# A change to a kernel

A Trainium2 kernel in raw Bass. Each change is traced through the code before it is run; then its result is given, and at the end why.

## The inputs

From the reference program:

~~~python
kernel_name = 'mk_flamingo_gated_d1_seqx_r4_d9e327'
~~~

The reference program's inputs, by name, type and shape:

~~~text
x: float32 [16, 512, 256]
ctx_512: float32 [16, 64, 128]
g_xattn: float32 [1]
g_ffn: float32 [1]
L0_xattn_Wk: float32 [256, 256]
L0_xattn_bk: float32 [256]
L0_xattn_Wq: float32 [256, 256]
L0_xattn_bq: float32 [256]
L0_xattn_Wv: float32 [256, 256]
L0_xattn_bv: float32 [256]
L0_xattn_Wck: float32 [128, 256]
L0_xattn_bck: float32 [256]
L0_xattn_Wcq: float32 [256, 256]
L0_xattn_bcq: float32 [256]
L0_xattn_Wcv: float32 [128, 256]
L0_xattn_bcv: float32 [256]
L0_xattn_Wp: float32 [256, 256]
L0_xattn_bp: float32 [256]
L0_ffn_router_w: float32 [256, 16]
L0_ffn_router_bias: float32 [16]
L0_ffn_expert_gate_w: float32 [15, 256, 128]
L0_ffn_expert_up_w: float32 [15, 256, 128]
L0_ffn_expert_down_w: float32 [15, 128, 256]
L0_ffn_conv_w: float32 [128, 256, 3]
L0_ffn_shared_up_w: float32 [256, 128]
L0_ffn_shared_down_w: float32 [128, 256]
~~~

## The kernel

This version passes the check below. Parts that the changes do not touch are left out, as marked.

~~~python
from contextlib import ExitStack
import concourse.bass as bass
from concourse import mybir
ALU = mybir.AluOpType
ACT = mybir.ActivationFunctionType
F32 = mybir.dt.float32
BF16 = mybir.dt.bfloat16
I32 = mybir.dt.int32
U32 = mybir.dt.uint32
AX = mybir.AxisListType.X
P = 128
HEAD_GROUP = 4
BIG = 1.0e30
EPS = 1e-5
PARTS = {
# ... lines 16 to 18 left out
class Events:
# ... lines 20 to 23 left out
    def start(self, kind, b):
        n = {k: len(self.names(k)) for k in PARTS}
# ... lines 26 to 35 left out
    def slot(self, kind, name, ring):
        before = self.start(kind, 1) - self.credit
        return (before + self.names(kind).index(name)) % ring
ROUTE_UNITS = {(0, 8): ("rT", 0), (0, 9): ("rT", 1), (0, 10): ("rT", 2), (0, 11): ("rT", 3), (0, 13): ("rl",), (1, 4): ("rk",)}
ROUTE_STEPS = {(0, 0): "stats", (0, 1): "aggregate", (0, 6): "normalise", (0, 14): "max", (0, 15): "shift", (0, 18): "sum",
               (0, 19): "invert", (0, 20): "probs", (0, 21): "top", (0, 22): "index", (1, 0): "as float",
# ... lines 42 to 44 left out
def attention_phase(nc, x, ctx, g_xattn, W, x1s, g_ffn, router_w, router_bias, xn_rows, lists, keep):
    B, T, C = x.shape
    TC, CC = ctx.shape[1:]
    H, D = 16, C // 16
    E, N = router_w.shape[1], B * T
    KC, QT = C // P, T // P
# ... lines 51 to 57 left out
    GROUP = [("X", 0), ("X", 1), ("A", 0), ("B", 0), ("A", 1), ("B", 1), ("C", 0),
             ("A", 2), ("B", 2), ("A", 3), ("B", 3), ("C", 2)]
# ... lines 60 to 68 left out
    def scalar_units(kind):
        prev, cur, nxt = PARTS[kind]
# ... lines 71 to 79 left out
    def slots(c, name, work, prev):
        out = []
        for k in range(SM_MID):
            if work:
                out.append(name + (k,))
            if prev and (c, k) in ROUTE_UNITS:
                out.append(ROUTE_UNITS[c, k])
        return out
    def vector_units(kind):
        prev, cur, nxt = PARTS[kind]
# ... lines 90 to 92 left out
        if prev:
# ... lines 94 to 96 left out
        if prev:
            out += [("yT", k) for k in range(KC)] + [("wp", t) for t in range(QT)]
        out += slots(0, ("sm", 1), cur, prev)
# ... lines 100 to 106 left out
        out += slots(1, ("sm", 0), nxt, prev)
# ... lines 108 to 112 left out
    def of_current(names):
        return lambda kind: names if PARTS[kind][1] else []
    def of_next(names):
        return lambda kind: names if PARTS[kind][2] else []
    LB = B - 1
# ... lines 118 to 121 left out
    YADD = Events(lambda kind: ([(1, 1)] if PARTS[kind][0] else []) + ([(0, 0), (0, 1), (1, 0)] if PARTS[kind][1] else []),
# ... lines 123 to 128 left out
    with ExitStack() as st:
        def sb(name, shape, dt=F32):
            return st.enter_context(nc.sbuf_tensor(name, shape, dt))
# ... lines 132 to 164 left out
        vst = sb("vst", [P, QT, KC, HU, 32])
        vcst = sb("vcst", [P, KC, HU // 2, 64])
        nmax = [sb(f"nmax{c}", [P, QT, HU, 2]) for c in range(KC)]
        mres = sb("mres", [P, QT, HU * 2])
        mparts = sb("mparts", [P, QT, 3, HU * 2], BF16)
        mT = [sb(f"mT{c}", [3 * HU * 2, T], BF16) for c in range(KC)]
        pt = [sb(f"pt{g}", [P, 10, 512]) for g in range(2)]
        ct = [sb(f"ct{g}", [P, 2, 512]) for g in range(2)]
        usum = {(w, g): sb(f"usum_{w}{g}", [P, T]) for w in ("x", "s") for g in range(2)}
        recip = {w: sb(f"recip_{w}", [P, QT, HEAD_GROUP]) for w in ("x", "s")}
        y = sb("y", [P, QT, H, D])
        yc = [sb(f"yc{g}", [P, QT, HEAD_GROUP, D]) for g in range(2)]
        yT = sb("yT", [P, KC, T])
        xr = sb("xr", [P, QT, C])
        xn2 = sb("xn2", [P, QT, C])
        xT2 = sb("xT2", [P, KC, T])
        stats2, mv2, rstd2 = sb("stats2", [P, QT, 6]), sb("mv2", [P, QT, 2]), sb("rstd2", [P, QT])
        wr, rb, gate2 = sb("router_w", [P, KC, E]), sb("router_b", [P, QT, E]), sb("gate2", [P, 1])
        before, ones = sb("before", [P, P], BF16), sb("ones", [P, P], BF16)
        NFILL = lists.shape[0] // P
        zeros = sb("zeros", [P, NFILL], I32)
        iota_i, iota = sb("iota_i", [P, QT, E], I32), sb("iota", [P, QT, E])
        tok_i, tok = sb("tok_i", [P, QT], I32), sb("tok", [P, QT])
        logit, prob = sb("logit", [P, QT, E]), sb("prob", [P, QT, E])
        m4, z4, s4 = sb("m4", [P, QT]), sb("z4", [P, QT]), sb("s4", [P, QT])
        top, topi = sb("top", [P, QT, 8]), sb("topi", [P, QT, 8], U32)
        topf, w2, wid2 = sb("topf", [P, QT, 2]), sb("w2", [P, QT, 2]), sb("wid2", [P, QT, 2])
        hot = [sb(f"hot{k}", [P, QT, E]) for k in range(2)]
        both = sb("both", [P, QT, E], BF16)
        place = sb("place", [P, QT, E])
        slotf = sb("slotf", [P, 2, QT])
        slot = sb("slot", [P, 2 * QT], U32)
        tokens = sb("tokens", [P, QT], I32)
        running = sb("running", [P, E])
        raw = {n: pt[0][:, i, :].rearrange("p (k c) -> p k c", k=KC) for i, n in enumerate(("q", "cq", "k"))}
        raw_ck = pt[0][:, 3, 0:C]
        passed = sem("passed")
        weights_in = sem("weights_in")
        setup_pool = sem("setup_pool")
        setup_vec = sem("setup_vec")
        setup_pe = sem("setup_pe")
        gate_ready = sem("gate_ready")
        scalar_filled = sem("scalar_filled")
        scalar_drained = sem("scalar_drained")
        vector_filled = sem("vector_filled")
        vector_drained = sem("vector_drained")
        pv_filled = sem("pv_filled")
        pv_drained = sem("pv_drained")
        norm_step = sem("norm_step")
        masked = sem("masked")
        y_added = sem("y_added")
        split_done = sem("split_done")
        h_ready = sem("h_ready")
        r_ready = sem("r_ready")
        m_ready = sem("m_ready")
        msplit_done = sem("msplit_done")
        msplit_step = sem("msplit_step")
        x_in = sem("x_in")
        ctx_in = sem("ctx_in")
        xr_in = sem("xr_in")
        xres_ready = sem("xres_ready")
        stats_ready = sem("stats_ready")
        mv_ready = sem("mv_ready")
        rstd_step = sem("rstd_step")
# ... lines 229 to 235 left out
        route_loaded, route_pool, route_vec = sem("route_loaded"), sem("route_pool"), sem("route_vec")
        gate2_ready, lists_zeroed = sem("gate2_ready"), sem("lists_zeroed")
# ... lines 238 to 240 left out
        hot_ready, slot_ready, scattered = sem("hot_ready"), sem("slot_ready"), sem("scattered")
# ... lines 242 to 244 left out
        def over_batches(eng, body):
            body("pro", 0)
            body("first", 0)
            with eng.Fori(1, B - 1) as b:
                body("mid", b)
            body("last", B - 1)
            body("post", B)
        @block.sync
        def _(sp):
# ... lines 254 to 308 left out
            sp.wait_ge(route_vec, 1)
            sp.dma_start(lists.rearrange("(p n) a -> p (n a)", p=P), zeros[:, :]).then_inc(lists_zeroed, 16)
            def body(kind, b, two_ahead=True):
                prev, cur, nxt = PARTS[kind]
# ... lines 313 to 319 left out
                if prev:
# ... lines 321 to 325 left out
                if prev:
# ... lines 327 to 331 left out
                if prev:
# ... lines 333 to 341 left out
            with sp.Fori(1, B - 2) as b:
                body("mid", b)
            body("mid", B - 2, two_ahead=False)
            body("last", B - 1)
            body("post", B)
        @block.gpsimd
        def _(pool):
            pool.memset(half[:, :], -0.5).then_inc(setup_pool, 1)
            pool.memset(ident[:, :], 0.0).then_inc(setup_pool, 1)
            pool.memset(tri[:, :, :], 0.0).then_inc(setup_pool, 1)
            pool.wait_ge(setup_pool, 3)
            pool.affine_select(out=ident[:, :], in_=ident[:, :], compare_op=ALU.not_equal, fill=1.0, base=0,
                               pattern=[[-1, P]], channel_multiplier=1).then_inc(setup_pool, 1)
            pool.affine_select(out=tri[:, :, :], in_=tri[:, :, :], compare_op=ALU.is_ge, fill=-BIG, base=0,
                               pattern=[[0, 4], [-1, P]], channel_multiplier=1).then_inc(setup_pool, 1)
            pool.wait_ge(setup_pool, 5)
            pool.tensor_copy(ident_b[:, :], ident[:, :]).then_inc(setup_pool, 1)
            pool.memset(vst[:, :, :, :, :], 0.0).then_inc(setup_pool, 1)
            pool.memset(vcst[:, :, :, :], 0.0).then_inc(setup_pool, 1)
            for c in range(KC):
                pool.wait_ge(setup_pool, 8 + c)
                pool.memset(stack[c][96:128, :, K0:ALLC], 1.0).then_inc(setup_pool, 1)
            pool.wait_ge(setup_pool, 10)
            pool.memset(vst[:, :, :, :, D:D + 1], 1.0).then_inc(setup_pool, 1)
            pool.memset(vcst[0:TC, :, :, D:D + 1], 1.0).then_inc(setup_pool, 1)
            pool.wait_ge(setup_pool, 12)
            pool.memset(vcst[TC:P, :, :, 32 + D:33 + D], 1.0).then_inc(setup_pool, 1)
            pool.wait_ge(setup_pool, 13)
            pool.memset(before[:, :], 1.0).then_inc(route_pool, 1)
            pool.memset(ones[:, :], 1.0).then_inc(route_pool, 1)
            pool.iota(iota_i[:, :, :], pattern=[[0, QT], [1, E]], base=0, channel_multiplier=0).then_inc(route_pool, 1)
            pool.iota(tok_i[:, :], pattern=[[P, QT]], base=0, channel_multiplier=1).then_inc(route_pool, 1)
            pool.iota(keep["starts"][:, :], pattern=[[N, E]], base=0, channel_multiplier=0,
                      allow_small_or_imprecise_dtypes=True).then_inc(route_pool, 1)
# ... lines 376 to 381 stand in the diff
                pool.tensor_scalar(rstd2[:, :], mv2[:, :, 1], EPS, None, ALU.add).then_inc(rstd2_step, 1)
                pool.wait_ge(rstd2_step, b)
                pool.tensor_tensor(rstd2[:, :], rstd2[:, :], half[:, :], ALU.pow).then_inc(rstd2_ready, 1)
            def scatter(b, i):
# ... lines 386 to 392 stand in the diff
            def rstd_of(kind, b):
                n = LN.upto(kind, b, 0)
                pool.wait_ge(mv_ready, n)
                pool.sem_inc(passed, 1)
                pool.tensor_scalar(rstd[:, :], mv[:, :, 1], EPS, None, ALU.add).then_inc(rstd_step, 1)
                pool.wait_ge(rstd_step, n)
                pool.tensor_tensor(rstd[:, :], rstd[:, :], half[:, :], ALU.pow).then_inc(rstd_ready, 1)
            def split_max(kind, b, c):
                n = MSPLIT.upto(kind, b, c)
                pool.wait_ge(vector_drained, VU.start(kind, b) if c == 0 else VU.upto(kind, b, ("sm", 1, NSM - 1)))
                if c == 1:
                    pool.wait_ge(vector_filled, VU.upto(kind, b, ("mT", 0)))
                pool.sem_inc(passed, 1)
                src = nmax[c][:, :, :, :].rearrange("p q h s -> p q (h s)")
                h, m, l = (mparts[:, :, i, :] for i in range(3))
                pool.tensor_copy(h, src).then_inc(msplit_step, 1)
                pool.wait_ge(msplit_step, 3 * n - 2)
                pool.tensor_tensor(mres[:, :, :], src, h, ALU.subtract).then_inc(msplit_step, 1)
                pool.wait_ge(msplit_step, 3 * n - 1)
                pool.sem_inc(passed, 1)
                pool.tensor_copy(m, mres[:, :, :]).then_inc(msplit_step, 1)
                pool.wait_ge(msplit_step, 3 * n)
                pool.tensor_tensor(l, mres[:, :, :], m, ALU.subtract).then_inc(msplit_done, 1)
            def residual_of(kind, b, c, part):
                n = SPLIT.upto(kind, b, c)
                if part == 0:
                    pool.wait_ge(h_ready, n)
                    pool.tensor_tensor(q32[:, :], q32[:, :], parts[:, 0, :], ALU.subtract).then_inc(r_ready, 1)
                else:
                    pool.wait_ge(m_ready, n)
# ... lines 423 to 430 stand in the diff
                    pool.wait_ge(scalar_drained, SU.upto(kind, b, ("st", c, len(GROUP) * g + k)))
                    pool.sem_inc(passed, 1)
                    if name[0] == "A":
                        v, pat = pt[g][:, s, 0:P], [[1, P]]
                    else:
                        step = {"B": 3 * P, "C": 2 * P}[name[0]]
                        v = pt[g][:, s, 0:512].rearrange("p (a k) -> p a k", k=P)[:, 0:4:step // P, :]
                        pat = [[0, 2], [1, P]]
                    pool.affine_select(out=v, in_=v, compare_op=ALU.is_ge, fill=0.0, base=0, pattern=pat,
                                       channel_multiplier=-1).then_inc(masked, 1)
            def add_cross(kind, b, c, g):
                pool.wait_ge(vector_drained, VU.upto(kind, b, ("tU", c, g, "s")))
                h = HU * c + HEAD_GROUP * g
                dst = y[:, :, h:h + HEAD_GROUP, :]
                pool.tensor_tensor(dst, dst, yc[g][:, :, :, :], ALU.add).then_inc(y_added, 1)
            def body(kind, b):
                prev, cur, nxt = PARTS[kind]
                for c in range(KC):
                    if cur:
                        split_max(kind, b, c)
                    if nxt and c == 0:
                        rstd_of(kind, b)
                    if prev and c == 0:
                        add_cross(kind, b, 1, 1)
                        pool.wait_ge(xr_in, b * 16)
                        for t in range(QT):
                            last = pool.tensor_tensor(xr[:, t, :], xr[:, t, :], bpg[:, :], ALU.add)
                        last.then_inc(xres_ready, 1)
                    if cur and c == 1:
                        add_cross(kind, b, 0, 1)
                    if nxt:
                        residual_of(kind, b, c, 0)
                    if prev and c == 0:
                        route_rstd(b)
                    if nxt:
                        residual_of(kind, b, c, 1)
                    if cur:
# ... lines 468 to 481 stand in the diff
            act.activation(gate[:, :], gate[:, :], ACT.Tanh).then_inc(gate_ready, 1)
            act.wait_ge(route_loaded, 16 * ROUTE_LOADS)
            act.activation(gate2[:, :], gate2[:, :], ACT.Tanh).then_inc(gate2_ready, 1)
            act.wait_ge(setup_vec, 7)
            def bank(kind, name):
                return banks_s[SU.slot(kind, name, RING)]
            def transposed(kind, b):
                for t in range(QT):
                    act.wait_ge(scalar_filled, SU.upto(kind, b, ("xT", t)))
                    ps = bank(kind, ("xT", t))
                    if t == QT - 1:
                        act.activation(ctxT[:, :], ps[:, KC * P:(KC + 1) * P], ACT.Copy)
                    src = ps[:, 0:KC * P].rearrange("p (k t) -> p k t", k=KC)
                    act.activation(xnT[:, :, t * P:(t + 1) * P], src, ACT.Copy).then_inc(scalar_drained, 1)
            def projected(kind, b, c):
                n = SPLIT.upto(kind, b, c)
                if n > 1 if kind == "pro" else True:
                    act.wait_ge(split_done, n - 1)
                for i, (at, w) in enumerate(((Q0, T), (CQ0, T), (K0, T), (KC0, TC))):
                    act.wait_ge(scalar_filled, SU.upto(kind, b, ("proj", c, i)))
                    act.activation(q32[:, at:at + w], bank(kind, ("proj", c, i))[:, 0:w], ACT.Identity,
                                   bias=bias[:, 2 * i + c:2 * i + c + 1]).then_inc(scalar_drained, 1)
                if n > 1 if kind == "pro" else True:
                    act.wait_ge(scr_written, 16 * (n - 1))
                act.wait_ge(scalar_drained, SU.upto(kind, b, ("proj", c, 3)))
                act.activation(parts[:, 0, :], q32[:, :], ACT.Copy).then_inc(h_ready, 1)
            def middle_part(kind, b, c):
                n = SPLIT.upto(kind, b, c)
                act.wait_ge(r_ready, n)
                act.activation(parts[:, 1, :], q32[:, :], ACT.Copy).then_inc(m_ready, 1)
            def unnormalised(kind, b, w, c, g):
                if c == 1:
                    act.wait_ge(vector_filled, VU.upto(kind, b, ("tU", 0, g, w)))
                elif g == 0:
                    act.wait_ge(vector_filled, VU.start(kind, b))
                elif PARTS[kind][0]:
# ... lines 518 to 530 left out
            def body(kind, b):
                prev, cur, nxt = PARTS[kind]
                for c in range(KC):
# ... lines 534 to 537 left out
                    if cur:
                        for k in range(NST):
                            exponentials(kind, b, c, k)
                            if k == 5 and nxt:
                                middle_part(kind, b, c)
                            if k == ROUTE_EXP and prev and c == 0:
                                route_exp(b)
                            if k == 18:
                                unnormalised(kind, b, "x", c, 0)
                        unnormalised(kind, b, "s", c, 0)
                        unnormalised(kind, b, "x", c, 1)
                        unnormalised(kind, b, "s", c, 1)
                    elif nxt:
                        middle_part(kind, b, c)
                    elif c == 0:
                        route_exp(b)
            over_batches(act, body)
        @block.vector
        def _(dve):
            dve.memset(zeros[:, :], 0).then_inc(route_vec, 1)
            dve.wait_ge(weights_in, 16 * NW)
            for i, n in enumerate(("q", "cq", "k")):
                dve.tensor_copy(wq[n][:, :, :, :].rearrange("p k c (d h) -> p (k c) d h", h=HU),
                                raw[n].rearrange("p k (c h d) -> p (k c) d h", c=KC, d=D)).then_inc(setup_vec, 1)
            dve.tensor_copy(wck[:, :, :].rearrange("p c (d h) -> p c d h", h=HU),
                            raw_ck.rearrange("p (c h d) -> p c d h", c=KC, d=D)).then_inc(setup_vec, 1)
            dve.tensor_copy(bias_perm[:, :].rearrange("r (d h) -> r d h", h=HU),
                            bias_rows[:, :].rearrange("r (h d) -> r d h", d=D)).then_inc(setup_vec, 1)
            dve.wait_ge(gate_ready, 1)
            dve.tensor_scalar(wp[:, :, :], wp[:, :, :], gate[:, 0:1], None, ALU.mult).then_inc(setup_vec, 1)
            dve.tensor_scalar(bpg[:, :], bpg[:, :], gate[:, 0:1], None, ALU.mult).then_inc(y_added, 4)
            dve.wait_ge(setup_pe, 1)
            dve.tensor_copy(bias[:, :], banks_v[0][:, 0:8]).then_inc(setup_vec, 1)
            dve.memset(recip["x"][:, :, :], 1.0).then_inc(pv_filled, 8)
            dve.memset(mres[:, :, :], 0.0).then_inc(pv_drained, 8)
            dve.wait_ge(pv_filled, 8)
            dve.wait_ge(setup_pool, 13)
            dve.wait_ge(route_pool, 6)
            dve.wait_ge(gate2_ready, 1)
# ... lines 577 to 583 stand in the diff
                dve.wait_ge(vector_filled, VU.upto(kind, b, name))
                return bank(kind, name)
            def ln_stats(kind, b):
                n = LN.upto(kind, b, 0)
                dve.wait_ge(x_in, 16 * n)
                for t in range(QT):
                    last = dve.bn_stats(stats[:, t, :], xt[:, t, :])
                last.then_inc(stats_ready, 1)
                dve.wait_ge(stats_ready, n)
                dve.sem_inc(passed, 1)
                for t in range(QT):
                    last = dve.bn_aggr(mv[:, t, :], stats[:, t, :])
                last.then_inc(mv_ready, 1)
            def ln_apply(kind, b):
                dve.wait_ge(rstd_ready, LN.upto(kind, b, 0))
                if kind != "pro":
                    dve.wait_ge(scalar_filled, SU.start(kind, b))
                for t in range(QT):
                    last = dve.tensor_scalar(xn[:, t, :], xt[:, t, :], mv[:, t, 0:1], rstd[:, t:t + 1],
                                             ALU.subtract, ALU.mult)
                last.then_inc(xn_ready, 1)
            def values(kind, b, c):
                if kind != "pro":
                    dve.wait_ge(pv_filled, PV.start(kind, b) if c == 1 else PV.upto(kind, b, ("s", 0, 1)))
                ps = filled(kind, b, ("v", c))
                dve.tensor_tensor(vst[:, :, c, :, 0:D], ps[:, :].rearrange("p (t h d) -> p t h d", t=QT, d=D),
                                  bv[:, c, :, :].rearrange("p t (h d) -> p t h d", d=D), ALU.add).then_inc(vector_drained, 1)
                ps = filled(kind, b, ("vc", c))
                for half_, col in ((0, 0), (1, 32)):
                    rows = slice(half_ * TC, (half_ + 1) * TC)
# ... lines 614 to 625 left out
            def route_step_of(kind, b, what):
                bc = [P, QT, E]
# ... lines 628 to 633 left out
                elif what == "aggregate":
# ... lines 635 to 639 left out
                elif what == "normalise":
# ... lines 641 to 645 left out
                elif what[0] == "rT":
# ... lines 647 to 650 left out
                elif what[0] == "rl":
                    ps = filled(kind, b, what)
                    dve.tensor_tensor(logit[:, :, :], ps[:, 0:QT * E].rearrange("p (t e) -> p t e", e=E), rb[:, :, :],
                                      ALU.add).then_inc(vector_drained, 1)
                elif what == "max":
                    dve.wait_ge(vector_drained, VU.upto(kind, b, ("rl",)))
                    link(dve.tensor_reduce(m4[:, :], logit[:, :, :], axis=AX, op=ALU.max))
                elif what == "shift":
# ... lines 659 to 661 left out
                elif what == "sum":
                    dve.wait_ge(logits_exp, b)
                    link(dve.tensor_reduce(z4[:, :], prob[:, :, :], axis=AX, op=ALU.add))
                elif what == "invert":
                    linked(b)
                    link(dve.reciprocal(z4[:, :], z4[:, :]))
                elif what == "probs":
                    linked(b)
                    link(dve.tensor_tensor(prob[:, :, :], prob[:, :, :], z4[:, :].unsqueeze(2).to_broadcast(bc), ALU.mult))
                elif what == "top":
# ... lines 672 to 676 left out
                elif what == "index":
# ... lines 678 to 682 left out
                elif what == "as float":
# ... lines 684 to 686 left out
                elif what == "hot":
                    linked(b)
                    dve.tensor_scalar(s4[:, :], s4[:, :], 1e-6, None, ALU.add)
                    for k in range(2):
                        last = dve.tensor_tensor(hot[k][:, :, :], iota[:, :, :],
                                                 topf[:, :, k].unsqueeze(2).to_broadcast(bc), ALU.is_equal)
                    link(last)
                elif what == "both":
                    linked(b)
                    dve.tensor_tensor(both[:, :, :], hot[0][:, :, :], hot[1][:, :, :], ALU.add).then_inc(hot_ready, 1)
                    dve.tensor_scalar(wid2[:, :, :], topf[:, :, :], float(E - 1), gate2[:, 0:1], ALU.is_equal, ALU.mult)
                    link(dve.reciprocal(s4[:, :], s4[:, :]))
                elif what == "weigh":
                    linked(b)
                    link(dve.tensor_tensor(w2[:, :, :], top[:, :, 0:2], s4[:, :].unsqueeze(2).to_broadcast([P, QT, 2]),
                                           ALU.mult))
                elif what[0] == "rk":
                    ps = filled(kind, b, what)
                    link(dve.tensor_tensor(place[:, :, :], ps[:, 0:QT * E].rearrange("p (t e) -> p t e", e=E),
                                           running[:, :].unsqueeze(1).to_broadcast(bc), ALU.add))
                    linked(b)
                    dve.tensor_tensor(running[:, :], running[:, :], ps[:, QT * E:(QT + 1) * E],
                                      ALU.add).then_inc(vector_drained, 1)
                elif what == "identity":
                    linked(b)
                    link(dve.tensor_tensor(wid2[:, :, :], w2[:, :, :], wid2[:, :, :], ALU.mult))
                elif what == "weights":
                    linked(b)
                    link(dve.tensor_reduce(keep["identity"][:, bass.ds((b - 1) * QT, QT)], wid2[:, :, :], axis=AX,
                                           op=ALU.add))
                    link(dve.scalar_tensor_tensor(out=keep["weight"][:, bass.ds((b - 1) * QT, QT), :], in0=w2[:, :, :],
                                                  scalar=gate2[:, 0:1], in1=wid2[:, :, :], op0=ALU.mult,
                                                  op1=ALU.subtract))
                elif what == "at":
                    dve.wait_ge(vector_drained, VU.upto(kind, b, ("rk",)))
                    for k in range(2):
                        link(dve.tensor_tensor(hot[k][:, :, :], hot[k][:, :, :], place[:, :, :], ALU.mult))
                elif what == "slots":
                    linked(b)
# ... lines 726 to 731 stand in the diff
                    linked(b)
                    dve.tensor_scalar(tok[:, :], tok[:, :], float(T), None, ALU.add)
                    dve.tensor_copy(keep["row"][:, bass.ds((b - 1) * 2, 2), :], slotf[:, :, :])
                    dve.tensor_copy(slot[:, :], slotf[:, :, :].rearrange("p k t -> p (k t)")).then_inc(slot_ready, 1)
            def maxima_and_route(kind, b, c, other, work):
                for k in range(SM_MID):
                    if work:
                        maxima(kind, b, other, (k,))
                    if PARTS[kind][0]:
                        for table in (ROUTE_UNITS, ROUTE_STEPS):
                            if (c, k) in table:
                                route_step_of(kind, b, table[c, k])
            def maxima(kind, b, c, ks):
                for k in ks:
                    what, qt, h, n = MAXU[k]
                    ps = filled(kind, b, ("sm", c, k))
                    if what == "cross":
                        src, dst = ps[:, :].rearrange("p (h t) -> p h t", t=TC), nmax[c][:, qt, :, 1]
                    else:
                        w = (qt + 1) * P
                        src = ps[:, 0:n * w].rearrange("p (h t) -> p h t", t=w)
                        dst = nmax[c][:, qt, h:h + n, 0]
                    dve.tensor_reduce(dst, src, axis=AX, op=ALU.max, negate=True).then_inc(vector_drained, 1)
            def max_transposed(kind, b, c):
                ps = filled(kind, b, ("mT", c))
                dve.tensor_copy(mT[c][:, :], ps[:, :].bitcast(BF16)[0:3 * HU * 2, 0:T]).then_inc(vector_drained, 1)
            def normalise(kind, b, c, g):
                n = 2 * YADD.upto(kind, b, (c, g)) - 2 * YADD.credit
                h = HU * c + HEAD_GROUP * g
# ... lines 761 to 774 left out
                    ps = filled(kind, b, ("wp", t))
                    dve.tensor_tensor(xr[:, t, :], ps[:, 0:C], xr[:, t, :], ALU.add).then_inc(vector_drained, 1)
            def body(kind, b):
                prev, cur, nxt = PARTS[kind]
                if nxt:
                    ln_stats(kind, b)
                if cur:
                    values(kind, b, 1)
                if prev:
                    normalise(kind, b, 1, 1)
                if nxt:
                    ln_apply(kind, b)
                if cur:
                    max_transposed(kind, b, 0)
                if prev:
                    output_rows(kind, b)
                for c in range(KC):
                    other = 1 - c
                    if c == 1:
                        if nxt:
                            values(kind, b, 0)
                        if cur:
                            normalise(kind, b, 0, 1)
                            max_transposed(kind, b, 1)
                    work = cur if c == 0 else nxt
                    maxima_and_route(kind, b, c, other, work)
                    if cur:
                        normalise(kind, b, c, 0)
                    if work:
                        maxima(kind, b, other, range(SM_MID, NSM))
# ... lines 805 to 811 stand in the diff
            pe.wait_ge(setup_vec, 5)
            pe.transpose(banks_v[0][:, 0:8], bias_perm[:, :], ident[0:8, 0:8]).then_inc(setup_pe, 1)
            pe.wait_ge(setup_vec, 7)
            pe.wait_ge(y_added, 4)
            pe.wait_ge(route_pool, 6)
            def claim_s(kind, b, name):
                n = SU.upto(kind, b, name) - RING
                if kind != "pro" or n > 0:
                    pe.wait_ge(scalar_drained, n)
                return banks_s[SU.slot(kind, name, RING)]
            def claim_v(kind, b, name):
                n = VU.upto(kind, b, name) - RING
                if kind != "pro" or n > 0:
                    pe.wait_ge(vector_drained, n)
                return banks_v[VU.slot(kind, name, RING)]
            def value_products(kind, b, c):
                ps = claim_v(kind, b, ("v", c))
                for t in range(QT):
                    for k in range(KC):
                        last = pe.matmul(ps[:, t * P:(t + 1) * P], xnT[:, k, t * P:(t + 1) * P],
                                         wv[:, k, c * P:(c + 1) * P], start=(k == 0), stop=(k == KC - 1))
                last.then_inc(vector_filled, 1)
                ps = claim_v(kind, b, ("vc", c))
                pe.matmul(ps[:, 0:P], ctxT[:, :], wcv[:, c * P:(c + 1) * P], start=True, stop=True).then_inc(vector_filled, 1)
            def transpose_max(kind, b, c):
                ps = claim_v(kind, b, ("mT", c))
                pe.wait_ge(msplit_done, MSPLIT.upto(kind, b, c))
                pe.sem_inc(passed, 1)
                for q in range(QT):
                    last = pe.transpose(ps[:, :].bitcast(BF16)[0:3 * HU * 2, q * P:(q + 1) * P],
                                        mparts[:, q, :, :].rearrange("p s h -> p (s h)"), ident_b[:, :])
                last.then_inc(vector_filled, 1)
            def transpose_inputs(kind, b):
                pe.wait_ge(xn_ready, LN.upto(kind, b, 0))
                pe.wait_ge(ctx_in, 32 * LN.upto(kind, b, 0))
                for t in range(QT):
                    ps = claim_s(kind, b, ("xT", t))
                    if t == QT - 1:
# ... lines 850 to 854 left out
            def transpose_sums(kind, b, c, g):
                for w in ("x", "s"):
                    ps = claim_v(kind, b, ("tU", c, g, w))
                    pe.wait_ge(pv_drained, PV.upto(kind, b, (w, c, g)) if PARTS[kind][1] and not (c, g) == (1, 1)
# ... lines 859 to 872 left out
            def score_unit(kind, b, c, k):
# ... lines 874 to 884 left out
                elif what == "A":
                    last = mm(ps[:, :], h, K0, P, Q0, T)
                elif what == "B":
# ... lines 888 to 916 left out
            def pv_self_products(kind, b, c, g, kt):
# ... lines 918 to 920 left out
                for j in range(4):
                    if kt == 0:
                        src = pt[g][:, PT_SLOT[("A", j)], :]
                    elif kt == 1:
                        src = pt[g][:, PT_SLOT[("B", j)], 0:3 * P]
                    elif kt == 3:
                        src = pt[g][:, PT_SLOT[("B", j)], 3 * P:]
# ... lines 928 to 933 left out
            def route_unit(kind, b, name):
# ... lines 935 to 940 left out
                elif name[0] == "rl":
                    pe.wait_ge(vector_drained, VU.upto(kind, b, ("rT", QT - 1)))
                    for t in range(QT):
                        for k in range(KC):
                            last = pe.matmul(ps[:, t * E:(t + 1) * E], xT2[:, k, t * P:(t + 1) * P], wr[:, k, :],
                                             start=(k == 0), stop=(k == KC - 1))
                else:
                    pe.wait_ge(hot_ready, b)
                    for t in range(QT + 1):
                        srcs = [(before, t)] if t < QT else []
                        srcs += [(ones, u) for u in range(t)]
                        for i, (m, u) in enumerate(srcs):
                            last = pe.matmul(ps[:, t * E:(t + 1) * E], m[:, :], both[:, u, :], start=(i == 0),
                                             stop=(i == len(srcs) - 1))
                last.then_inc(vector_filled, 1)
            def main(kind, b, c):
                prev, cur, nxt = PARTS[kind]
# ... lines 958 to 964 left out
                for k in range(NST):
# ... lines 966 to 973 left out
                    if prev and (c, k) in ROUTE_UNITS:
# ... lines 975 to 1002 left out
            def body(kind, b):
                prev, cur, nxt = PARTS[kind]
                if cur:
                    value_products(kind, b, 1)
                if prev:
# ... lines 1008 to 1013 left out
                if prev:
# ... lines 1015 to 1017 left out
                if prev:
# ... lines 1019 to 1030 left out
def expert_tiles(N, ER):
    return (2 * N // P + ER + LANES) // LANES * LANES
def expert_phase(nc, W, sc, keep, N):
    ER, C, I = W["expert_gate_w"].shape
    E = ER + 1
    KC = C // P
    NT = expert_tiles(N, ER)
    xn_rows, lists, results = sc["xn_rows"], sc["lists"], sc["results"]
    with ExitStack() as st:
        def sb(name, shape, dt=F32):
            return st.enter_context(nc.sbuf_tensor(name, shape, dt))
# ... lines 1042 to 1049 left out
        tiles = sb("tiles", [P, E])
        tiles_i = sb("tiles_i", [P, E], I32)
        ends = [sb(f"ends{i}", [P, E]) for i in range(2)]
        num_i, num = sb("num_i", [1, NT], I32), sb("num", [1, NT])
        ge = sb("ge", [1, NT, ER])
        jump = sb("jump", [P, E])
# ... lines 1056 to 1063 left out
        table = sb("table", [1, NSTEP, 4], I32)
        rows_i = sb("rows_i", [1, NT], I32)
        idx = [sb(f"idx{r}", [P, 1], I32) for r in range(LANES)]
# ... lines 1067 to 1087 left out
        def _(sp):
# ... lines 1089 to 1095 left out
            def fetch(i, r, k):
                if not isinstance(k, int) or k > 0:
                    sp.wait_ge(x_in[r], 16 * k)
                row = sp.value_load(rows_i[0:1, bass.ds(i, 1)], min_val=0, max_val=ER * N)
                sp.dma_start(idx[r][:, :], lists[bass.ds(row, P), :]).then_inc(idx_in[r], 16)
# ... lines 1101 to 1115 left out
        def _(pool):
            pool.memset(ident[:, :], 0.0).then_inc(pool_setup, 1)
            pool.memset(table[:, :, :], 0).then_inc(pool_setup, 1)
            pool.iota(num_i[:, :], pattern=[[1, NT]], base=0, channel_multiplier=0).then_inc(pool_setup, 1)
            pool.iota(jump[:, :], pattern=[[0, E]], base=N, channel_multiplier=0,
                      allow_small_or_imprecise_dtypes=True).then_inc(pool_setup, 1)
            pool.wait_ge(pool_setup, 4)
            pool.affine_select(out=ident[:, :], in_=ident[:, :], compare_op=ALU.not_equal, fill=1.0, base=0,
                               pattern=[[-1, P]], channel_multiplier=1).then_inc(pool_setup, 1)
# ... lines 1125 to 1182 left out
        def _(dve):
# ... lines 1184 to 1192 left out
            link(dve.tensor_scalar(tiles[:, :], tiles[:, :], float(P - 1), None, ALU.add))
# ... lines 1194 to 1198 left out
            for d in (1, 2, 4, 8):
                link(dve.tensor_copy(ends[1 - src][:, 0:d], ends[src][:, 0:d]))
                link(dve.tensor_tensor(ends[1 - src][:, d:E], ends[src][:, d:E], ends[src][:, 0:E - d], ALU.add))
                src = 1 - src
            link(dve.scalar_tensor_tensor(out=jump[:, :], in0=tiles[:, :], scalar=-float(P), in1=jump[:, :],
# ... lines 1204 to 1210 left out
            link(dve.scalar_tensor_tensor(out=offset[:, :], in0=num[:, :], scalar=float(P), in1=offset[:, :],
                                          op0=ALU.mult, op1=ALU.add))
            link(dve.tensor_scalar(offset[:, :], offset[:, :], float(ER * N), None, ALU.min))
            link(dve.tensor_scalar(expert[:, :], expert[:, :], float(ER - 1), None, ALU.min))
            dve.tensor_copy(rows_i[:, :], offset[:, :]).then_inc(rows_ready, 1)
            link(dve.tensor_scalar(table[:, 1:NT + 1, 0], expert[:, :], float(KC * 2 * I), None, ALU.mult))
            dve.tensor_scalar(table[:, 3:NT + 3, 1], expert[:, :], float(C), None, ALU.mult).then_inc(table_ready, 1)
            bc = [P, ROWS, ER]
            link(dve.tensor_tensor(past[:, :, :], row.unsqueeze(2).to_broadcast(bc),
                                   starts[:, 1:E].unsqueeze(1).to_broadcast(bc), ALU.is_ge))
            link(dve.tensor_tensor(past[:, :, :], past[:, :, :], jump[:, 0:ER].unsqueeze(1).to_broadcast(bc), ALU.mult))
            link(dve.tensor_reduce(back[:, :], past[:, :, :], axis=AX, op=ALU.add))
            link(dve.tensor_scalar(spare_row[:, :], ends[src][:, ER - 1:ER], float(P), None, ALU.mult))
# ... lines 1224 to 1291 left out
def combine_phase(nc, x1s, g_ffn, W, sc, keep, out):
    B, T, C = out.shape
    QT, KC = T // P, C // P
    I = W["shared_up_w"].shape[1]
# ... lines 1296 to 1298 left out
    with ExitStack() as st:
        def sb(name, shape, dt=F32):
            return st.enter_context(nc.sbuf_tensor(name, shape, dt))
# ... lines 1302 to 1334 left out
        def over_batches(eng, body):
            body("pro", 0, 0)
            body("first", 0, 0)
            with eng.Fori(0, (B - 2) // 2) as i:
                body("mid", 2 * i + 1, 1)
                body("mid", 2 * i + 2, 0)
            body("last", B - 1, 1)
# ... lines 1342 to 1348 left out
        def _(sp):
# ... lines 1350 to 1364 left out
            with sp.Fori(0, B // 2 - 1) as i:
                body(2 * i, 0, True)
                body(2 * i + 1, 1, True)
            for i in range(2):
                body(B - 2 + i, i, False)
            for i in range(2):
                sp.wait_ge(saved[i], 16 * B // 2)
        @block.gpsimd
        def _(pool):
# ... lines 1374 to 1376 left out
            pool.affine_select(out=ident[:, :], in_=ident[:, :], compare_op=ALU.not_equal, fill=1.0, base=0,
                               pattern=[[-1, P]], channel_multiplier=1).then_inc(pool_setup, 1)
            with pool.Fori(0, B // 2) as k:
# ... lines 1380 to 1406 left out
        def _(dve):
# ... lines 1408 to 1445 left out
            with dve.Fori(0, B // 2 - 1) as k:
                for i in range(2):
                    body(2 * k + i, i, True)
            for i in range(2):
                body(B - 2 + i, i, False)
# ... lines 1451 to 1472 left out
                    last.then_inc(gu_filled, 1)
                if nxt:
                    q = 1 - par if cur else 0
                    pe.wait_ge(xn_in[q], loads(n, q))
                    for k in range(KC):
                        for t in range(QT):
                            last = pe.transpose(psT[k][:, t * P:(t + 1) * P], xn[q][:, t, k * P:(k + 1) * P], ident[:, :])
                        last.then_inc(xT_filled, 1)
                if cur:
                    pe.wait_ge(h_ready, b + 1)
                    if kind != "first":
                        pe.wait_ge(done, 2 * b)
                    for i in range(2):
                        for t in range(2):
                            last = pe.matmul(psD[i][:, t * C:(t + 1) * C], h[:, (2 * i + t) * P:(2 * i + t + 1) * P],
                                             down[:, :], start=True, stop=True)
                        last.then_inc(down_filled, 1)
            over_batches(pe, body)
def flamingo_gated_block(nc, x, ctx_512, g_xattn, g_ffn, Wk, bk, Wq, bq, Wv, bv, Wck, bck, Wcq, bcq, Wcv, bcv, Wp, bp,
                         router_w, router_bias, expert_gate_w, expert_up_w, expert_down_w, conv_w, shared_up_w,
                         shared_down_w, out):
    B, T, C = x.shape
    N, QT, E = B * T, T // P, router_w.shape[1]
    attention = dict(Wk=Wk, bk=bk, Wq=Wq, bq=bq, Wv=Wv, bv=bv, Wck=Wck, bck=bck, Wcq=Wcq, bcq=bcq, Wcv=Wcv, bcv=bcv,
                     Wp=Wp, bp=bp)
    ffn = dict(router_w=router_w, router_bias=router_bias, expert_gate_w=expert_gate_w, expert_up_w=expert_up_w,
               expert_down_w=expert_down_w, conv_w=conv_w, shared_up_w=shared_up_w, shared_down_w=shared_down_w)
    def dram(name, shape, dt=F32):
        return nc.dram_tensor(name, shape, dt, kind="Internal").ap()
    x1 = dram("x1", (B, T, C))
    scratch = dict(
        xn_rows=dram("xn_rows", (N, C)),
        lists=dram("lists", (E * N + P, 1), I32),
        results=dram("results", (expert_tiles(N, E - 1) * P, C)))
    with ExitStack() as st:
        keep = dict(weight=st.enter_context(nc.sbuf_tensor("keep_weight", [P, B * QT, 2], F32)),
                    identity=st.enter_context(nc.sbuf_tensor("keep_identity", [P, B * QT], F32)),
                    row=st.enter_context(nc.sbuf_tensor("keep_row", [P, B * 2, QT], F32)),
                    counts=st.enter_context(nc.sbuf_tensor("keep_counts", [P, E], F32)),
                    starts=st.enter_context(nc.sbuf_tensor("keep_starts", [P, E], F32)))
        attention_phase(nc, x, ctx_512, g_xattn, attention, x1, g_ffn, router_w, router_bias, scratch["xn_rows"],
                        scratch["lists"], keep)
        expert_phase(nc, ffn, scratch, keep, N)
        combine_phase(nc, x1, g_ffn, ffn, scratch, keep, out)
_INS = ['x', 'ctx_512', 'g_xattn', 'g_ffn', 'L0_xattn_Wk', 'L0_xattn_bk', 'L0_xattn_Wq', 'L0_xattn_bq', 'L0_xattn_Wv',
        'L0_xattn_bv', 'L0_xattn_Wck', 'L0_xattn_bck', 'L0_xattn_Wcq', 'L0_xattn_bcq', 'L0_xattn_Wcv', 'L0_xattn_bcv',
        'L0_xattn_Wp', 'L0_xattn_bp', 'L0_ffn_router_w', 'L0_ffn_router_bias', 'L0_ffn_expert_gate_w',
        'L0_ffn_expert_up_w', 'L0_ffn_expert_down_w', 'L0_ffn_conv_w', 'L0_ffn_shared_up_w', 'L0_ffn_shared_down_w']
_OUTS = [((16, 512, 256), 'float32')]
def kernel(**inputs):
    import numpy as _np
    import concourse.bacc as _bacc
    from concourse import mybir as _mybir
    from concourse.bass_utils import run_bass_kernel_spmd as _run
    nc = _bacc.Bacc("TRN2", target_bir_lowering=False, num_devices=1)
    arrays, args = {}, []
    for name in _INS:
        a = _np.ascontiguousarray(inputs[name])
        arrays[f"in_{name}_dram"] = a
        args.append(nc.dram_tensor(f"in_{name}_dram", a.shape, _mybir.dt.from_np(a.dtype), kind="ExternalInput").ap())
    for i, (shape, dtype) in enumerate(_OUTS):
        dt = _mybir.dt.from_np(_np.dtype(dtype))
        args.append(nc.dram_tensor(f"out_{i}_dram", shape, dt, kind="ExternalOutput").ap())
    flamingo_gated_block(nc, *args)
    r = _run(nc, [arrays], core_ids=[0])
    return r.results[0]["out_0_dram"]
~~~

## The check

Each version is built for the chip and then run in the instruction-level simulator with its race detector on. The run must end, and the outputs must be finite and agree with the reference within bounds. A version can fail by a data race, a semaphore race, a deadlock, NaN or inf, wrong values, a read of memory that it has not written, or a refusal by the build. The simulator fills memory that was never written with NaN and refuses most reads of bytes that still belong to an earlier tile. The race detector takes semaphore waits and drains, with what follows from them, as order. Queue order serves between TensorE's matmuls and transposes, except in the row-tile case below; on another engine it does not order a compute instruction's write after an earlier compute instruction's read, whatever the distance. It also counts as data races, when nothing orders them, two engines on one PSUM bank and 32-partition quadrant, reads included; two matmuls from different row tiles of one tiling mode into one bank and quadrant; and two Pool instructions in which different Q7 cores both read or both write the same 16 partitions, the cores being counted from each operand's start partition. A wait on an engine's compute instruction covers its earlier compute instructions. Most reads of SBUF or PSUM bytes last written under another tensor's name are refused, padding included.

## Change 1, to the kernel above

~~~diff
--- before.py
+++ after.py
@@ -376,6 +376,7 @@
             pool.wait_ge(route_pool, 5)
             pool.affine_select(out=before[:, :], in_=before[:, :], compare_op=ALU.is_gt, fill=0.0, base=0,
                                pattern=[[1, P]], channel_multiplier=-1).then_inc(route_pool, 1)
+            SCATTERS = {(0, 0): (2, 3, 4), (0, 1): (5, 6, 7), (1, 1): (0, 1)}
             def route_rstd(b):
                 pool.wait_ge(mv2_ready, b)
                 pool.sem_inc(passed, 1)
@@ -386,7 +387,6 @@
                 if i == 0:
                     pool.wait_ge(slot_ready, b)
                     pool.sem_inc(passed, 1)
-                    pool.wait_ge(lists_zeroed, 16)
                 pool.indirect_dma_start(
                     out=lists[:, :], out_offset=bass.IndirectOffsetOnAxis(ap=slot[:, i:i + 1], axis=0),
                     in_=tokens[:, i % QT:i % QT + 1], in_offset=None).then_inc(scattered, 16)
@@ -423,8 +423,9 @@
                     pool.tensor_tensor(parts[:, 2, :], q32[:, :], parts[:, 1, :], ALU.subtract).then_inc(split_done, 1)
             def mask_group(kind, b, c, g):
                 for k, name in enumerate(GROUP):
-                    if (c, g) == (1, 1) and PARTS[kind][0] and k >= 4:
-                        scatter(b, k - 4)
+                    if k in (3, 4, 5) and PARTS[kind][0]:
+                        for i in SCATTERS.get((c, g), ())[k - 3:k - 2]:
+                            scatter(b, i)
                     if name[0] == "X":
                         continue
                     s = PT_SLOT[name]
@@ -468,14 +469,18 @@
                         mask_group(kind, b, c, 0)
                         mask_group(kind, b, c, 1)
                         add_cross(kind, b, c, 0)
-                    elif prev and c == 1:
-                        for i in range(2 * QT):
-                            scatter(b, i)
-                if prev:
-                    pool.wait_ge(scattered, 16 * 2 * QT * b)
+                    elif prev:
+                        for g in range(2):
+                            for i in SCATTERS.get((c, g), ()):
+                                scatter(b, i)
             pool.wait_ge(setup_vec, 7)
             pool.wait_ge(y_added, 4)
+            pool.wait_ge(route_vec, 7)
+            pool.wait_ge(lists_zeroed, 16)
             over_batches(pool, body)
+            for i in range(2, 2 * QT):
+                scatter(B, i)
+            pool.wait_ge(scattered, 16 * (2 * QT * B + 2 * QT - 2))
         @block.scalar
         def _(act):
             act.wait_ge(weights_in, 16 * NW)
@@ -577,7 +582,11 @@
             dve.tensor_copy(iota[:, :, :], iota_i[:, :, :]).then_inc(route_vec, 1)
             dve.tensor_copy(tok[:, :], tok_i[:, :]).then_inc(route_vec, 1)
             dve.tensor_copy(running[:, :], keep["starts"][:, :]).then_inc(route_vec, 1)
-            dve.wait_ge(route_vec, 4)
+            dve.memset(tokens[:, :], 0).then_inc(route_vec, 1)
+            dve.memset(slotf[:, :, :], float(E * N)).then_inc(route_vec, 1)
+            dve.wait_ge(route_vec, 6)
+            dve.tensor_copy(slot[:, :], slotf[:, :, :].rearrange("p k t -> p (k t)")).then_inc(route_vec, 1)
+            dve.wait_ge(route_vec, 7)
             def bank(kind, name):
                 return banks_v[VU.slot(kind, name, RING)]
             def filled(kind, b, name):
@@ -726,6 +735,7 @@
                     for k in range(2):
                         last = dve.tensor_reduce(slotf[:, k, :], hot[k][:, :, :], axis=AX, op=ALU.add)
                     link(last)
+                    dve.wait_ge(scattered, 16 * (2 * QT * b - 2))
                     link(dve.tensor_copy(tokens[:, :], tok[:, :]))
                     assert chained[0] == CHAIN, chained
                 else:
@@ -805,7 +815,7 @@
             over_batches(dve, body)
             dve.wait_ge(slot_ready, B)
             dve.tensor_copy(keep["counts"][:, :], running[:, :]).then_inc(route_vec, 1)
-            dve.wait_ge(route_vec, 5)
+            dve.wait_ge(route_vec, 8)
         @block.tensor
         def _(pe):
             pe.wait_ge(setup_pool, 13)
~~~

### Trace

1. The hunks, in order.
 - (a) Pool gets the Python dict `SCATTERS`, which maps (c, g) to scatter numbers.
 - (b) `scatter` loses `pool.wait_ge(lists_zeroed, 16)`.
 - (c) `mask_group` issues scatters at k = 3, 4, 5 according to the dict; before, (1,1) issued them from k = 4 on.
 - (d) The branch without `cur` follows the dict. The wait on `scattered` at the end of each body goes. Waits on `route_vec` 7 and `lists_zeroed` 16 come before the loop, and six scatters and a final wait after it.
 - (e) DVE setup fills `tokens`, `slotf` and `slot`, taking `route_vec` to 7.
 - (f) DVE waits on `scattered` before writing `tokens`.
 - (g) The last `route_vec` wait becomes 8.

2. Constants: x is 16 × 512 × 256, so B = 16, QT = 4 and 2*QT = 8. The `PARTS` table is left out; its uses show `prev` in mid, last and post, that is b = 1..16.

3. Slices in (c). `[k - 3:k - 2]` takes one entry: at (0,0), k = 3, 4, 5 give 2, 3, 4; at (0,1) they give 5, 6, 7; at (1,1) they give 0, 1, nothing. (1,0) is absent and gives nothing. The tests stand before `continue` and k = 3 is ("B", 0), so no entry is skipped. Each prev body issues eight scatters in the order 2..7, 0, 1. In post, c = 0 issues 2..7, and c = 1 issues 0, 1 through g = 1.

4. Which batch does each scatter carry? In body b, scatters 0 and 1 follow `slot_ready` b and carry the fresh slots. Scatters 2..7 of body b come earlier and carry the slots written in body b-1. In body 1 they carry the setup fill. After post, `scatter(B, i)` for i = 2..7 sends the remainder of the last batch. All eight columns of every real batch are therefore sent once, provided `slot` and `tokens` stay unchanged until the next body's six have finished.

5. Is that protected? DVE has `dve.wait_ge(scattered, 16 * (2 * QT * b - 2))` before the `tokens` copy, and the `slot` copy comes later on that engine.
 - Body 1: the wait is 96, and six dummies make 96.
 - Body 8: 56 earlier plus 6 is 62; 62*16 = 992, and the wait is 16*62.
 - Body 16: 120 + 6 = 126, wait 2016.

 The value is the full total of everything issued so far, so all earlier reads of `slot` and `tokens` are covered, including 0 and 1 of the previous body.

6. Can other increments meet that wait? The next increments come from scatters 0 and 1 of body b. Scatter 0 waits `slot_ready` b, whose increment comes from the `slot` copy after the DVE wait. At most 16*(8b-2) can have been posted, so the Trainium skill's warning about several DMAs sharing one semaphore does not bite: no partial count of a later DMA can fill in. The final wait is 16*(128 + 6) = 2144, and 8*16 + 6 = 134 scatters are issued. Exact.

7. Does the new DVE wait close a cycle? The step that writes `tokens` follows "at", which waits for ("rk",), unit (1, 4), so it lies in c = 1. With `cur`, DVE has passed `max_transposed(kind, b, 1)` by then; that needs PE's `transpose_max`, hence `msplit_done` from `split_max(kind, b, 1)`. Pool issues this after both mask groups of c = 0. The six scatters are therefore already issued, and they contain no wait of their own. In post, Pool's c = 0 work needs `normalise(1, 1)` and the early route statistics, both before that DVE step. No cycle.

8. Pool now stops for `slot_ready` at k = 3 of (1,1), not 4. Could DVE need the mask of ("B", 0) first? PV products of kt = 0 read all four A slots, and A3 is k = 9; those of kt = 1 read B0..B3, the last at k = 10. Whatever needed masks of this group was already beyond the old stop at k = 4. The exact positions in `main` are left out, but the step earlier releases nothing that any of these products could use alone.

9. The removed body-end wait. Did it order anything else? It guarded `slot` and `tokens`, now step 5. `slotf` and `tok` are reused by DVE across bodies: Pool still waits `slot_ready` in (1,1), and its following `add_cross(kind, b, 1, 1)` in the next body increments `y_added`. That path is unchanged, apart from its stop on DMA completion.

10. Setup. `route_vec` counts zeros 1, iota 2, tok 3, running 4, tokens 5, slotf 6, slot copy 7. The copy to `slot` follows the wait at 6; DVE waits 7 before its bodies, and Pool waits 7 before scattering. Buffers are written under their own names before the first read. The ending copy makes 8, matching (g). Pool has given `route_pool` 6 and `setup_pool` before it waits, so setup has no cycle. `lists_zeroed` depends only on SP after `route_vec` 1, and Pool has it before any scatter.

11. The dummy target. `float(E * N)` is row E*N of `lists`, which has E*N + P rows: in bounds. The fp32 value to U32 is a multiple of 8192 and small enough to be exact. Its value 0 equals the zero fill, and expert slots lie below E*N, so results do not change. No link is added, so the `CHAIN` assertion holds.

12. Are the dummies a race in DRAM? Six DMAs write row E*N, each from all 128 partitions, with no wait between them. The Trainium skill says one writer of a repeated row lands in a plain scatter, and nothing orders DMAs; here every writer carries 0, so the bytes are determined. Whether the detector sees overlap is not settled by the code. Scatters of one batch were already in flight together with `out=lists[:, :]`, so whole-tensor extents were not counted against each other; only a detector that resolves indices would object.

13. Weighing. Slot reuse, counts, setup and wait cycles close with exact numbers. The riskiest new access is the DVE overwrite of `slot` and `tokens` under scatters carried into the next body; `dve.wait_ge(scattered, 16 * (2 * QT * b - 2))` closes it. The repeated dummy row leaves a small possibility of a data race. The forecast is a pass.

Verdict before the run: it passes the check (chance of passing: 77 in 100).

### Result

The version failed with a data race.

~~~text
RaceCondition: Single-core race (core 0)
WRITE(lists) without proper synchronization with prior op WRITE(lists) that updates scattered to 16, but this WRITE only waited on scattered >= 0. Both are SDMA packets (numbered per (queue, engine) ring, over the whole run, in the order their producers registered them): prior is packets on SWDGE queue 0 (qPoolDynamic) engines 0,1,2,3,4,5,6,7,8,9,10,11,12,13,14,15 (#0 on engine 0); current is packets on SWDGE queue 0 (qPoolDynamic) engines 0,1,2,3,4,5,6,7,8,9,10,11,12,13,14,15 (#1 on engine 0): the two DMAs spray these bytes over their engines differently (or the simulator does not know which  [cut]
Prior Instruction I-608 :  PL DMACopy out=[dt.int32@lists_set:[[1, 131200], [1, 1]]] in=[dt.int32@tokens_set+2:[[4, 128], [1, 1]], dt.uint32@slot_set+2:[[8, 128], [1, 1]], R[Pool_last_index_606]] queue=qPoolDynamic mode=Copy oob_is_err=True cce_op=AluOpType.bypass single_packet=False ant_dge_precooked=False  update:S[scattered]+=16
Current Instruction I-616 :  PL DMACopy out=[dt.int32@lists_set:[[1, 131200], [1, 1]]] in=[dt.int32@tokens_set+3:[[4, 128], [1, 1]], dt.uint32@slot_set+3:[[8, 128], [1, 1]], R[Pool_last_index_614]] queue=qPoolDynamic mode=Copy oob_is_err=True cce_op=AluOpType.bypass single_packet=False ant_dge_precooked=False  update:S[scattered]+=16
~~~

## Trying a fix

Step 12 named this possible fault: I-608 (`slot_set+2`) and I-616 (`slot_set+3`), scatters 2 and 3 of body 1, both write row `E * N`, unordered ("scattered >= 0"; the message is cut). The `slotf` memset must give way to distinct rows for all 768 dummy writes.

~~~diff
--- before.py
+++ after.py
@@ -584,5 +584,8 @@
             dve.tensor_copy(running[:, :], keep["starts"][:, :]).then_inc(route_vec, 1)
             dve.memset(tokens[:, :], 0).then_inc(route_vec, 1)
-            dve.memset(slotf[:, :, :], float(E * N)).then_inc(route_vec, 1)
+            dve.wait_ge(route_vec, 5)
+            for k in range(2):
+                last = dve.tensor_scalar(slotf[:, k, :], tok[:, :], float(E * N - 7 * P + k * T), None, ALU.add)
+            last.then_inc(route_vec, 1)
             dve.wait_ge(route_vec, 6)
             dve.tensor_copy(slot[:, :], slotf[:, :, :].rearrange("p k t -> p (k t)")).then_inc(route_vec, 1)
~~~

Column i now names rows E*N + (i-7)*P + p, so scatters 2 to 7 are disjoint and end at the last row of `lists`. Five blocks lie in the last expert's list; they repeat its zero fill, and the DVE wait for 96 puts every real write after them. Counts and space stay as they were. The remaining risk is an ordering that the removed body-end wait supplied in left-out code, or a detector that ignores indices; a pass is likelier. Chance of passing: 80 in 100.

The patched version passed the check.

The run confirms that disjoint rows end the race; the patched version was not run on a chip. It cures the fault, adding no wait between scatters. "must give way" is too strong: a wait between the dummy scatters would also serve, at the cost of their overlap. It gives up keeping dummies out of the real lists: columns 2 to 6 now rely on the zero fill and the later wait.

## Why change 1 failed

The rule comes from the check: two unordered writes of the same bytes race, whatever the values. The Trainium skill's DMA page agrees that nothing orders DMAs across the 16 engines. Before the change only real slots were scattered; `place` adds `running` to the rank, so their rows are likely distinct.

On a chip (not run) the result would not suffer: every colliding write carries 0, so either order leaves 0.

The trace in hindsight. Step 12 found the place: "Six DMAs write row E*N, each from all 128 partitions, with no wait between them." It then excused it because "every writer carries 0, so the bytes are determined". Between separate DMAs the check counts unordered accesses and grants nothing for equal values.

Its second argument, that scatters of one batch were already in flight together, is true but pointed the other way. Real slots are likely all distinct, so a detector that resolves indices passes those and objects to the dummies. A detector that took the whole `lists` extent would have refused the passing kernel, which left the resolving kind as a main case.

Step 12 also stretched the skill's rule on a repeated index, which concerns one DMA, to six separate ones, and left out that the rule asks for unique indices within one DMA. Step 11 checked bounds and value but not uniqueness. Step 13 should have ranked this overlap, present in body 1 whatever the timing, above the `slot` overwrite, which its count does close.

The patched version shows that uniqueness needed no larger `lists`: the rows of the last list hold only the zero fill when the dummies are written, and the DVE wait keeps real writes behind the dummies.

To carry over. When a change adds dummy indirect scatters, compute the row of every partition and column: rows shared between DMAs with no semaphore wait or explicit drain between them race under this check, even if all write the same value.
